# A change to a kernel

A Trainium2 kernel in raw Bass. Each change is traced through the code before it is run; then its result is given, and at the end why.

## The inputs

The reference program's inputs, by name, type and shape:

~~~text
L0_attn_a_x: float32 [2, 1024, 256]
L0_attn_a_Wq: float32 [256, 256]
L0_attn_a_Wk: float32 [256, 64]
L0_attn_a_Wv: float32 [256, 64]
L0_attn_a_Wo: float32 [256, 256]
L0_attn_a_b_out: float32 [256]
L0_attn_b_W_in: float32 [768, 256]
L0_attn_b_b_in: float32 [768]
L0_attn_b_W_out: float32 [256, 256]
L0_attn_b_b_out: float32 [256]
L0_ffn_Wr: float32 [256, 4]
L0_ffn_br: float32 [4]
L0_ffn_Wg: float32 [4, 256, 1024]
L0_ffn_Wu: float32 [4, 256, 1024]
L0_ffn_Wd: float32 [4, 1024, 256]
L1_attn_a_Wq: float32 [256, 256]
L1_attn_a_bq: float32 [256]
L1_attn_a_Wk: float32 [256, 256]
L1_attn_a_bk: float32 [256]
L1_attn_a_Wv: float32 [256, 256]
L1_attn_a_bv: float32 [256]
L1_attn_a_Wo: float32 [256, 256]
L1_attn_a_bo: float32 [256]
L1_attn_b_Wq: float32 [256, 256]
L1_attn_b_bq: float32 [256]
L1_attn_b_Wk: float32 [64, 256]
L1_attn_b_bk: float32 [64]
L1_attn_b_Wv: float32 [64, 256]
L1_attn_b_bv: float32 [64]
L1_attn_b_Wo: float32 [256, 256]
L1_attn_b_bo: float32 [256]
L1_ffn_gate_w: float32 [256, 8]
L1_ffn_w_gate: float32 [8, 256, 176]
L1_ffn_w_up: float32 [8, 256, 176]
L1_ffn_w_down: float32 [8, 176, 256]
L1_ffn_sw_gate: float32 [256, 352]
L1_ffn_sw_up: float32 [256, 352]
L1_ffn_sw_down: float32 [352, 256]
~~~

## The kernel

This version passes the check below. Parts that the changes do not touch are left out, as marked.

~~~python
from contextlib import ExitStack
import concourse.bass as bass
from concourse import mybir
ALU = mybir.AluOpType
ACT = mybir.ActivationFunctionType
AX_X = mybir.AxisListType.X
F32 = mybir.dt.float32
BF16 = mybir.dt.bfloat16
U32 = mybir.dt.uint32
P = 128
D = 256
FT = D // P
NB, SEQ = 2, 1024
NTOK = NB * SEQ
NT = NTOK // P
BT = SEQ // P
NG = NT // 4
LN_EPS = 1e-5
L1_TILES = 2 * NT + 8 - 1
RING = 3
GQ = 4
QK_COLS = D + D // GQ
NEG = -1e30
COLS = [(half, j) for half in range(2) for j in range(4 * half + 4)]
STEPS = [(i, j, c) for c, (half, j) in enumerate(COLS) for i in range(max(j, 4 * half), 4 * half + 4)]
LAST_STEP = [max(s for s, step in enumerate(STEPS) if step[2] == c) for c in range(len(COLS))]
GROUPS = [(0,), (1,), (2, 3), (4,), (5,), (6,), (7,), (8,), (9,), (10, 11)]
# ... lines 28 to 44 stand in the diff
        self.x = self.sb("x_res", [P, NT, D], F32)
        self.yn = self.sb("y_norm", [P, NT, D], F32)
        self.yt = self.sb("y_t", [P, FT, NTOK], F32)
        self.cx_pad = self.sb("ctx", [P, NT * D + D], F32)
        self.cx = self.cx_pad[:, 0:NT * D]
        self.stats = self.sb("ln_stats", [P, NT, 6], F32)
        self.mv = self.sb("ln_mv", [P, NT, 2], F32)
        self.rstd = self.sb("ln_rstd", [P, NT], F32)
        self.vareps = self.sb("ln_vareps", [P, NT], F32)
        self.mhalf = self.sb("minus_half", [P, NT], F32)
        self.half = self.sb("plus_half", [P, NT], F32)
        self.identf = self.sb("identf", [P, P], F32)
        self.identb = self.sb("identb", [P, P], BF16)
        self.region = {"w": self.sb("region_w", [P, 24576], F32), "a": self.sb("region_a", [P, 11450], F32)}
        self.psum = ctx.enter_context(nc.psum_tensor("psum", [P, 8, 512], F32))
        self.bank = [self.psum[:, i, :] for i in range(8)]
        self.sorted = nc.dram_tensor("sorted_rows", [L1_TILES * P, D], F32, kind="Internal").ap()
        self.results = nc.dram_tensor("result_rows", [L1_TILES * P, D], F32, kind="Internal").ap()
        self.zeros_out = self.sem("zeros_out")
    def sb(self, name, shape, dt):
        return self.ctx.enter_context(self.nc.sbuf_tensor(name, shape, dt))
    def sem(self, name):
        return self.ctx.enter_context(self.nc.semaphore(name))
# ... lines 68 to 71 left out
class Carve:
    def __init__(self, region, at=0):
        self.region, self.at = region, at
    def take(self, free, dt=F32, parts=P):
        n = 1
        for f in free:
            n *= f
        words = n if dt == F32 else (n + 1) // 2
        v = self.region[0:parts, self.at:self.at + words]
        self.at += words
        assert self.at <= self.region.shape[1], self.at
        if dt != F32:
            v = v.bitcast(dt)
        if len(free) == 2:
            v = v.rearrange("p (a b) -> p a b", a=free[0])
        if len(free) == 3:
            v = v.rearrange("p (a b c) -> p a b c", a=free[0], b=free[1])
        return v
# ... lines 90 to 92 left out
class Counted:
    def __init__(self, sem, base):
        self.sem, self.base = sem, base
    def at(self, n):
        return n + self.base if self.base else n
class Stage:
    def count(self, c, kind, **totals):
        counted = []
        for name, total in totals.items():
            key = f"{kind}_{name}"
            sem, base = c.counted.get(key) or (c.sem(key), 0)
            counted.append(Counted(sem, base))
# ... lines 105 to 113 left out
class Start(Stage):
    def __init__(self, c, x, identf, identb):
        self.c, self.x_dram, self.identf, self.identb = c, x, identf, identb
        self.x_in = [c.sem(f"x_in{g}") for g in range(NG)]
        self.const_in = c.sem("const_in")
        self.consts = c.sem("consts_set")
        self.zeros = c.cx_pad[:, NT * D:NT * D + D]
    def sync(self, sp):
# ... lines 122 to 125 left out
        sp.dma_start(c.identf[:, :], self.identf).then_inc(self.const_in, 16)
# ... lines 127 to 142 left out
class LayerNorm(Stage):
    def __init__(self, c, k, before):
        self.c, self.k, self.before = c, k, before
        self.stat = c.shared_sem("ln_stat")
        self.aggr = c.shared_sem("ln_aggr")
        self.veps = c.shared_sem("ln_veps")
        self.rstd = c.shared_sem("ln_rstd")
        self.norm = c.shared_sem("ln_norm")
        self.turned = c.shared_sem("ln_turned")
        self.yt0 = c.shared_sem("ln_yt0")
        self.yt1 = c.shared_sem("ln_yt1")
# ... lines 154 to 158 left out
    def vector(self, dve):
# ... lines 160 to 166 left out
        def normalize(g):
            dve.wait_ge(self.rstd, NG * k + g + 1)
            for t in range(4 * g, 4 * g + 4):
                dve.tensor_scalar(c.yn[:, t, :], c.x[:, t, :], c.mv[:, t, 0:1], c.rstd[:, t:t + 1],
                                  ALU.subtract, ALU.mult).then_inc(self.norm, 1)
# ... lines 172 to 206 left out
    def scalar(self, act):
        c, k = self.c, self.k
        for g in range(NG):
            act.wait_ge(self.turned, FT * (NG * k + g) + 1)
            act.activation(c.yt[:, 0, 512 * g:512 * g + 512], c.bank[4 + 2 * (g % 2)][:, :],
                           ACT.Copy).then_inc(self.yt0, 1)
class Project(Stage):
    def __init__(self, c, k, source, w, before):
        self.c, self.k, self.source, self.w, self.before = c, k, source, w, before
        self.turned = c.shared_sem("project_turned")
        self.ot0 = c.shared_sem("project_ot0")
        self.ot1 = c.shared_sem("project_ot1")
        self.prod = c.shared_sem("project_prod")
        self.added = c.shared_sem("project_added")
# ... lines 221 to 247 left out
    def scalar(self, act):
        c, k = self.c, self.k
        for g in range(NG):
            act.wait_ge(self.turned, FT * (NG * k + g) + 1)
            act.activation(c.yt[:, 0, 512 * g:512 * g + 512], c.bank[4 + 2 * (g % 2)][:, :],
                           ACT.Copy).then_inc(self.ot0, 1)
# ... lines 254 to 270 left out
        eng.wait_ge(self.added, NT * self.k + 4 * g + 4)
class Attention(Stage):
    def __init__(self, c, name, ln, hd, w, wo, tables, bias, bias_out, mask_q, identb, side_loads, late_loads):
        self.c, self.ln, self.hd = c, ln, hd
        self.nkv = D // GQ // hd
        self.units = NB * self.nkv
# ... lines 277 to 282 stand in the diff
        self.max_at = 64 if self.srows <= 64 else 0
        self.copies = (0, 64) if self.max_at else (0,)
        assert self.srows <= P
        nc = c.nc
        self.q_dram = nc.dram_tensor(name + "_q", [3, NB * D, SEQ], BF16, kind="Internal").ap()
        self.k_dram = nc.dram_tensor(name + "_k", [3, NB * D // GQ, SEQ], BF16, kind="Internal").ap()
        r = Carve(c.region["a"])
        self.wo = r.take([FT, D])
        self.v = r.take([self.units, BT, hd])
# ... lines 292 to 295 left out
        self.kp = [r.take([SEQ], BF16) for _ in range(SLOTS)]
        self.vp = [r.take([BT, 32]) for _ in range(SLOTS)]
        self.mparts = [r.take([4, P], BF16) for _ in range(2)]
        self.mneg = [r.take([4, GQ]) for _ in range(2)]
        self.mrest = [r.take([4, GQ]) for _ in range(2)]
        self.mrows = [r.take([512], BF16) for _ in range(2)]
        self.rden = [r.take([4, GQ]) for _ in range(2)]
        yn, yt = Carve(c.yn.rearrange("p t d -> p (t d)")), Carve(c.yt[:, 0, :])
        self.qp_words = [at.take([GQ * SEQ // 2]) for at in (yn, yn, yt)]
        self.qp = [words.bitcast(BF16).rearrange("p (h t) -> p h t", h=GQ) for words in self.qp_words]
        both = r.at
        self.w = r.take([FT, 3 * P])
        self.cos = r.take([BT, hd])
        self.sin = r.take([BT, hd])
        self.bias = r.take([3 * P])
        cx = Carve(c.cx)
        self.rot = [cx.take([QK_COLS]) for _ in range(2)]
        self.rotb = [cx.take([QK_COLS]) for _ in range(2)]
        self.qk = [cx.take([QK_COLS]) for _ in range(4)]
        self.rest = [cx.take([512]) for _ in range(2)]
        self.parts = [r.take([3, 512], BF16) for _ in range(3)]
        r = Carve(c.region["a"], both)
        self.acc = r.take([512])
# ... lines 319 to 324 stand in the diff
         self.pads, self.vp_in, self.ring, self.ring_done, self.m_neg, self.m_in0, self.m_in1,
         self.st, self.exp, self.masked, self.pv, self.acc_out, self.den, self.biased) = \
            self.count(c, "attn", w_in=64, wo_in=16 * (5 if self.max_at else 3),
            q_in=16 * len(self.terms) * len(self.copies) * u, k_in=48 * len(self.copies) * u, prod=NT, rotm=3 * NT if hd == 8 else NT + 1,
            qk_done=NT, v_done=NT, turned=3 * NG, part1=3 * NG, rest_done=3 * NG, part2=3 * NG, part3=3 * NG,
            parts_out0=16 * NG, parts_out1=16 * NG, parts_out2=16 * NG, pads=2 + self.slot_pads * SLOTS, vp_in=u, ring=RING_UNIT * u,
            ring_done=RING_UNIT * u, m_neg=8 * u, m_in0=16 * u, m_in1=16 * u,
            st=len(STEPS) * u, exp=len(STEPS) * u, masked=BT * u, pv=len(COLS) * u, acc_out=2 * u, den=2 * u,
# ... lines 333 to 341 left out
    def every_unit(self, eng, unit, ahead=1):
        unit(0, 0, left=self.units - 1)
        rounds = (self.units - 1 - ahead) // SLOTS
        with eng.Fori(0, rounds) as k:
            for i in range(1, SLOTS + 1):
                unit(k * SLOTS + i, i % SLOTS, left=ahead)
        for u in range(1 + rounds * SLOTS, self.units):
            unit(u, u % SLOTS, left=self.units - 1 - u)
# ... lines 350 to 373 stand in the diff
        return 2 * (self.ring_turn_max(u if isinstance(u, int) else 2, half) % 2)
    def turn_out_bank(self, u, half):
        return 2 * (self.ring_turn_out(u if isinstance(u, int) else 2, half) % 2)
    def in_ring(self, eng, item):
        eng.wait_ge(self.ring.sem, self.ring.at(item + 1))
    def out_of_ring(self, eng, item):
        eng.wait_ge(self.ring_done.sem, self.ring_done.at(item + 1))
    def sync(self, sp):
        d, hd = self.dram, self.hd
        for dst, src in ((self.w, d["w"].rearrange("(f p) n -> p f n", p=P)),
# ... lines 384 to 386 left out
            sp.dma_start(dst, src).then_inc(self.w_in.sem, 16)
        for dst, src in ((self.wo, d["wo"].rearrange("(f p) n -> p f n", p=P)),
                         (self.bias_out, d["bias_out"].partition_broadcast(P)),
                         (self.mq, d["mq"])):
            sp.dma_start(dst, src).then_inc(self.wo_in.sem, 16)
        if self.max_at:
            sp.dma_start(self.mq_low[64:P], d["mq"][0:64, :]).then_inc(self.wo_in.sem, 16)
            sp.dma_start(self.ident_low[64:P], d["identb"][0:64, :]).then_inc(self.wo_in.sem, 16)
        def load(u, slot):
# ... lines 396 to 406 left out
        def load_max(u, half, slot):
            self.out_of_ring(sp, self.ring_turn_max(u, half))
            sp.dma_start(self.qp[slot][self.krows:self.srows, :, 512 * half:512 * half + 512],
                         self.mrows[half][0:3 * GQ, :]).then_inc(self.m_in[half].sem, 16)
        for n in range(3 * NG):
# ... lines 412 to 414 left out
            if f < FT:
                dst = self.q_dram[:, b * D + P * f:b * D + P * f + P, at:at + 512]
            else:
                dst = self.k_dram[:, b * rows:b * rows + rows, at:at + 512]
# ... lines 419 to 432 left out
        sp.wait_ge(self.pads.sem, self.pads.at(2 + self.slot_pads * SLOTS))
# ... lines 434 to 443 left out
        if self.late_loads:
            sp.wait_ge(self.pv.sem, self.pv.at(self.units * len(COLS)))
        for late in self.late_loads:
            late(sp)
    def gpsimd(self, pool):
        c, hd = self.c, self.hd
        self.ln.ready(pool, NG - 1)
        pads = [(parts, 0.0) for parts in self.mparts]
        for slot in range(SLOTS):
# ... lines 453 to 465 left out
        pool.wait_ge(self.wo_in.sem, self.wo_in.at(16 * (5 if self.max_at else 3)))
# ... lines 467 to 470 left out
        def copy_v(u, slot):
            pool.tensor_copy(self.vp[slot][:, :, 0:hd],
                             v_flat[:, bass.ds(u * (BT * hd), BT * hd)].rearrange("p (b d) -> p b d", d=hd))\
                .then_inc(self.vp_in.sem, 1)
        def split_max(u, half):
            neg, rest = self.mneg[half], self.mrest[half]
            part = [self.mparts[half][:, :, GQ * i:GQ * i + GQ] for i in range(3)]
            done = u * 8 + 4 * half
            self.out_of_ring(pool, self.ring_max(u, len(MAX_STEPS) - 1 if half else 7))
            if not (isinstance(u, int) and u == 0):
                self.in_ring(pool, self.ring_turn_max(u - 1, half))
            pool.nop(nofuse=True)
            pool.tensor_copy(part[0], neg).then_inc(self.m_neg.sem, 1)
            pool.wait_ge(self.m_neg.sem, self.m_neg.at(done + 1))
            pool.tensor_tensor(rest, neg, part[0], ALU.subtract).then_inc(self.m_neg.sem, 1)
            pool.wait_ge(self.m_neg.sem, self.m_neg.at(done + 2))
            pool.nop(nofuse=True)
            pool.tensor_copy(part[1], rest).then_inc(self.m_neg.sem, 1)
            pool.wait_ge(self.m_neg.sem, self.m_neg.at(done + 3))
            pool.tensor_tensor(part[2], rest, part[1], ALU.subtract).then_inc(self.m_neg.sem, 1)
            pool.wait_ge(self.m_neg.sem, self.m_neg.at(done + 4))
        def unit(u, slot, left):
            first = isinstance(u, int) and u == 0
            for s, (i, j, col) in enumerate(STEPS):
                if i == j:
                    p = self.p[col % P_RING][:, :, i % 4, :]
                    pool.wait_ge(self.exp.sem, self.exp.at(u * len(STEPS) + (s + 1)))
                    pool.nop(nofuse=True)
                    pool.affine_select(p, p, pattern=[[0, GQ], [1, P]],
                                       channel_multiplier=-1, base=0, compare_op=ALU.is_ge, fill=0.0)\
# ... lines 501 to 507 stand in the diff
                    split_max(u + 1, 0)
            if left:
                split_max(u + 1, 1)
        pool.wait_ge(self.v_done.sem, self.v_done.at(NT))
        pool.wait_ge(self.pads.sem, self.pads.at(2 + self.slot_pads * SLOTS))
# ... lines 513 to 515 left out
    def vector(self, dve):
        c, hd = self.c, self.hd
        heads = QK_COLS // hd
        by_head = lambda z: z.rearrange("p (n d) -> p n d", d=hd)
        dve.wait_ge(self.w_in.sem, self.w_in.at(64))
        if hd != 8:
            dve.tensor_tensor(self.cos, self.cos, self.sin, ALU.add).then_inc(self.rotm.sem, 1)
        def rotate(t):
            bt = t % BT
# ... lines 525 to 529 left out
            v = self.v[:, (t // BT) * self.nkv:(t // BT + 1) * self.nkv, bt, :]
# ... lines 531 to 563 left out
        for g in range(NG + 1):
            if g < NG:
                for t in range(4 * g, 4 * g + 4):
                    rotate(t)
            if g:
                for i in range(4):
                    if i < 3:
# ... lines 571 to 590 stand in the diff
                dve.wait_ge(self.m_in[half].sem, self.m_in[half].at(u * 16))
            dve.tensor_copy(self.mrows[half][0:3 * GQ, :],
                            c.bank[self.turn_max_bank(u, half)][0:3 * GQ, 0:256].bitcast(BF16))\
                .then_inc(self.ring_done.sem, 1)
        def normalize(u, half):
            z = c.bank[self.turn_out_bank(u, half)].rearrange("p (i h e) -> p i h e", i=4, e=32)
            at = u * (GQ * hd) + (u // self.nkv) * (BT * D - D) + 4 * half * D
            dst = c.cx_pad[:, bass.ds(at, 4 * D)].rearrange("p (i n) -> p i n", i=4)[:, :, 0:GQ * hd]
            self.in_ring(dve, self.ring_turn_out(u, half))
            dve.reciprocal(self.rden[half], z[:, :, :, hd]).then_inc(self.den.sem, 1)
            dve.wait_ge(self.den.sem, self.den.at(u * 2 + half + 1))
# ... lines 602 to 629 stand in the diff
    def scalar(self, act):
        c = self.c
        def first(n):
            rows = P if n % 3 < FT else QK_COLS - D
            act.wait_ge(self.turned.sem, self.turned.at(n + 1))
            if n >= 3:
                act.wait_ge(self.parts_out[n % 3].sem, self.parts_out[n % 3].at(16 * (n // 3)))
            act.activation(self.parts[n % 3][0:rows, 0, :], c.bank[4 + n % 4][0:rows, :], ACT.Copy)\
                .then_inc(self.part1.sem, 1)
        def second(n):
            rows = P if n % 3 < FT else QK_COLS - D
            act.wait_ge(self.rest_done.sem, self.rest_done.at(n + 1))
            act.activation(self.parts[n % 3][0:rows, 1, :], self.rest[n % 2][0:rows], ACT.Copy)\
                .then_inc(self.part2.sem, 1)
        for g in range(NG):
            for i in range(4):
                if i < 3:
                    first(3 * g + i)
                if i:
                    second(3 * g + i - 1)
        self.all_parts_out(act)
        def acc_out(u, half):
            act.wait_ge(self.pv.sem, self.pv.at(u * len(COLS) + (len(COLS) if half else 4)))
            if not (isinstance(u, int) and u == 0 and half == 0):
                self.in_ring(act, self.ring_turn_out(u, 0) if half else self.ring_turn_out(u - 1, 1))
            act.activation(self.acc, c.bank[ACC_BANK][:, :], ACT.Copy).then_inc(self.acc_out.sem, 1)
        def unit(u, slot, left):
            first = isinstance(u, int) and u == 0
            for s, (i, j, col) in enumerate(STEPS):
                act.wait_ge(self.st.sem, self.st.at(u * len(STEPS) + s + 1))
                if not (first and col < P_RING):
                    act.wait_ge(self.pv.sem, self.pv.at(u * len(COLS) + (col + 1 - P_RING)))
# ... lines 662 to 670 stand in the diff
    def tensor(self, pe):
        c, hd = self.c, self.hd
        pe.wait_ge(self.w_in.sem, self.w_in.at(64))
        def turn(g):
            pe.wait_ge(self.qk_done.sem, self.qk_done.at(4 * g + 4))
            self.ln.ready(pe, NG - 1)
            for f in range(3):
# ... lines 678 to 681 left out
                for q in range(4):
                    mm = pe.transpose(c.bank[4 + n % 4][0:rows, P * q:P * q + P],
                                      self.qk[q][:, P * f:P * f + rows], c.identf[:, :])
                mm.then_inc(self.turned.sem, 1)
        for g in range(NG):
            self.ln.ready(pe, g)
            for t in range(4 * g, 4 * g + 4):
                if t >= 4:
                    pe.wait_ge(self.rotm.sem, self.rotm.at(3 * (t - 3) if hd == 8 else t - 2))
# ... lines 691 to 699 left out
        pe.wait_ge(self.rotm.sem, self.rotm.at(3 * NT if hd == 8 else NT + 1))
        pe.wait_ge(self.wo_in.sem, self.wo_in.at(16 * (5 if self.max_at else 3)))
        def max_scores(u, k, slot):
# ... lines 703 to 710 left out
            for b in range(2):
                bank = c.bank[self.ring_bank(u, k) + b]
                head = h + b if half == 0 else h
                q = qp[lo_row:hi_row, head, P * i:P * i + P]
                lo = 512 * b * half
                n = min(512, (i + 1) * P - lo)
                diag = half == 0 or b == 1
                mm = pe.matmul(bank[:, 0:n], q, kp[lo_row:hi_row, lo:lo + n], start=True, stop=not diag,
                               skip_group_check=True)
                if diag and self.max_at:
# ... lines 721 to 728 left out
        def turn_max(u, half):
            pe.wait_ge(self.m_neg.sem, self.m_neg.at(u * 8 + (4 * half + 4)))
            self.out_of_ring(pe, self.ring_turn_max(u, half) - 2)
            for i in range(4):
                mm = pe.transpose(c.bank[self.turn_max_bank(u, half)].bitcast(BF16)[:, P * i:P * i + P],
                                  self.mparts[half][:, i, :], c.identb[:, :])
            mm.then_inc(self.ring.sem, 1)
        def turn_out(u, half):
            pe.wait_ge(self.acc_out.sem, self.acc_out.at(u * 2 + half + 1))
            self.out_of_ring(pe, self.ring_turn_out(u, half) - 2)
            for i in range(4):
                mm = pe.transpose(c.bank[self.turn_out_bank(u, half)][:, P * i:P * i + P],
                                  self.acc[:, P * i:P * i + P], c.identf[:, :])
            mm.then_inc(self.ring.sem, 1)
        def scores(u, s, slot, first):
            i, j, col = STEPS[s]
            if s == 0 or s == 10:
                rows_in = self.m_in[0 if s == 0 else 1]
                pe.wait_ge(rows_in.sem, rows_in.at((u + 1) * 16))
            if not (first and s < 3):
                pe.wait_ge(self.exp.sem, self.exp.at(u * len(STEPS) + (s - 2)))
            bank = c.bank[ST_BANKS[s % 3]]
            mm = pe.matmul(bank[:, :], self.kp[slot][0:self.srows, P * j:P * j + P],
# ... lines 752 to 797 stand in the diff
        for k in range(8, 12):
# ... lines 799 to 805 stand in the diff
    def finished(self, pe, g):
        if g == 0:
            self.out_of_ring(pe, RING_UNIT * self.units - 1)
class Routing(Stage):
    def __init__(self, c, kind, ln, experts, top, w, bias, const, carve, **more):
# ... lines 811 to 813 left out
        assert experts * (NT + 1) <= 512 and self.tiles <= L1_TILES
        r, e = carve, experts
        late = Carve(c.region["a"], c.region["a"].shape[1] - 2 * top * NT)
        self.weight = [late.take([NT]) for _ in range(top)]
        self.placei = [late.take([NT]).bitcast(U32) for _ in range(top)]
        self.w = r.take([FT, e])
        self.b = r.take([e])
        self.order = r.take([e])
        t = lambda: r.take([NT, e])
        self.z, self.pr, self.left, self.eq, self.place = t(), t(), t(), t(), t()
        self.hit = [t() for _ in range(top)]
# ... lines 825 to 847 left out
    def sync(self, sp):
# ... lines 849 to 852 left out
        for dst, src in ((self.lower, q["lower"]), (self.ones, q["ones"]),
                         (self.edges, q["edges"].partition_broadcast(P)),
                         (self.numbers, q["numbers"][0:self.tiles].partition_broadcast(P))):
            sp.dma_start(dst, src).then_inc(self.const_in.sem, 16)
    def w_loaded(self, eng):
        eng.wait_ge(self.w_in.sem, self.w_in.at(32 if self.dram_b is not None else 16))
    def gpsimd(self, pool):
        for e in range(self.e):
            pool.memset(self.order[:, e:e + 1], float(self.e - e)).then_inc(self.orders.sem, 1)
# ... lines 862 to 874 left out
    def scalar(self, act):
        act.wait_ge(self.prod.sem, self.prod.at(1))
        act.activation(self.logits, self.c.bank[2][:, :], ACT.Copy).then_inc(self.logits_set.sem, 1)
        act.wait_ge(self.shifted.sem, self.shifted.at(1))
        act.activation(self.pr, self.z, ACT.Exp).then_inc(self.exp.sem, 1)
# ... lines 880 to 883 left out
    def choose(self, dve):
# ... lines 885 to 897 left out
        dve.wait_ge(self.exp.sem, self.exp.at(1))
# ... lines 899 to 902 left out
        left = self.pr
        for k in range(self.top):
# ... lines 905 to 910 left out
            if k + 1 < self.top:
# ... lines 912 to 914 left out
                left = self.left
# ... lines 916 to 920 left out
        e, before = self.e, self.c.bank[3]
# ... lines 922 to 931 left out
    def find_places(self, dve):
        e = self.e
        then = self.then
        before = self.c.bank[3][:, 0:e * (NT + 1)].rearrange("p (t e) -> p t e", e=e)
# ... lines 936 to 945 left out
        for k in range(self.top):
            then(dve, dve.tensor_tensor(self.eq, self.place, self.hit[k], ALU.mult))
            then(dve, dve.tensor_reduce(self.placef, self.eq, AX_X, ALU.add))
            dve.tensor_copy(self.placei[k], self.placef).then_inc(self.places.sem, 1)
            if k + 1 < self.top:
                dve.wait_ge(self.places.sem, self.places.at(k + 1))
# ... lines 952 to 955 left out
    def scatter(self, pool):
        c = self.c
        pool.wait_ge(self.places.sem, self.places.at(self.top))
# ... lines 959 to 985 left out
class Routed(Routing):
    def __init__(self, c, ln, experts, weights, w, bias, const, carve):
        tiles = NT + experts - 1
        super().__init__(
            c, "routed", ln, experts, 1, w, bias, const, carve, y_in=16 * tiles, y_turned=tiles, y_set=tiles,
            gprod=2 * tiles, uprod=2 * tiles, silu=2 * tiles, h_done=2 * tiles, h_turned=2 * tiles, ht0=tiles,
            ht1=tiles, down=tiles, o_set=tiles, o_out=16 * tiles, gathered0=64, gathered1=64, gathered2=64,
            gathered3=64, added=NT)
        (self.y_in, self.y_turned, self.y_set, self.gprod, self.uprod, self.silu, self.h_done, self.h_turned,
         self.ht0, self.ht1, self.down, self.o_set, self.o_out, *gathered, added) = self.more
        self.gathered, self.added, self.back = gathered, [added], [c.yn]
        self.weights, self.hidden = weights, weights.hidden // experts
        self.wg, self.wu = weights.wg, weights.wu
        self.wd = weights.wd.rearrange("p j d -> p (j d)")
        assert self.hidden == 1024
        r = carve
        self.y = r.take([D])
        self.yt = r.take([FT, P])
        self.g = r.take([self.hidden])
        self.h = r.take([self.hidden])
        self.ht = r.take([self.hidden // P, P])
        self.o = r.take([D])
# ... lines 1008 to 1036 left out
    def tensor(self, pe):
# ... lines 1038 to 1064 left out
        def down(k, first):
# ... lines 1066 to 1070 left out
            last = self.hidden // P - 1
# ... lines 1072 to 1089 left out
    def scalar(self, act):
        super().scalar(act)
        c = self.c
        def out(k, first):
# ... lines 1094 to 1096 left out
            act.activation(self.o, c.bank[7][:, 0:D], ACT.Copy).then_inc(self.o_set.sem, 1)
# ... lines 1098 to 1134 left out
class TopTwo(Routing):
    def __init__(self, c, ln, experts, weights, w, const, carve):
# ... lines 1137 to 1153 left out
        take = lambda free: [r.take(free) for _ in range(RING)]
# ... lines 1155 to 1198 left out
    def region_free(self, eng):
        for slot in self.o_out:
            eng.wait_ge(slot.sem, slot.at(16 * (self.tiles // RING)))
    def shared_steps(self, groups, up, down):
        m = self.weights.shared_tiles
        lo, hi = groups[0] * m, groups[-1] * m + m
# ... lines 1205 to 1282 left out
    def scalar(self, act):
# ... lines 1284 to 1294 left out
        def out(i, j, k):
# ... lines 1296 to 1298 left out
            act.activation(self.o[j], self.o_bank, ACT.Copy).then_inc(self.o_set.sem, 1)
# ... lines 1300 to 1354 left out
class KeyedSum(Stage):
    def __init__(self, c, name, ln, w, bias, cos, sin, wo, bias_out):
        self.c, self.ln = c, ln
        self.dram = (w, bias, cos, sin, wo, bias_out)
        r = Carve(c.region["a"])
        self.w = r.take([FT, 3 * D])
        self.bias = r.take([3 * D])
        self.cos = r.take([BT, P])
        self.sin = r.take([BT, P])
        self.wo = r.take([FT, D])
        self.bias_out = r.take([D])
        self.k = r.take([NT, D])
        self.ta = [r.take([2, P]) for _ in range(2)]
        self.tb = [r.take([2, P]) for _ in range(2)]
        self.ws = [r.take([FT, D]) for _ in range(NB)]
        self.ones = r.take([1])
        self.ss = r.take([NT])
        self.norm = r.take([NT])
        self.rnorm = r.take([NT])
        (self.w_in, self.prod, self.lin, self.v_done, self.cosm, self.sinm, self.rot, self.square, self.root,
         self.floor, self.rec, self.kv, self.sums, self.scaled, self.xy, self.biased, self.one) = (
            c.sem(f"{name}_{n}") for n in
            "w_in prod lin v_done cosm sinm rot square root floor rec kv sums scaled xy biased one".split())
    def sync(self, sp):
        w, bias, cos, sin, wo, bias_out = self.dram
        for dst, src in ((self.w, w.rearrange("(f p) n -> p f n", p=P)), (self.bias, bias.partition_broadcast(P)),
# ... lines 1381 to 1384 left out
            sp.dma_start(dst, src).then_inc(self.w_in, 16)
    def gpsimd(self, pool):
# ... lines 1387 to 1394 left out
        def root(b):
            s = slice(b * BT, b * BT + BT)
            pool.wait_ge(self.square, (b + 1) * BT)
# ... lines 1398 to 1409 left out
    def tensor(self, pe):
# ... lines 1411 to 1424 left out
        for b in range(NB):
            pe.wait_ge(self.kv, (b + 1) * BT)
# ... lines 1427 to 1440 left out
    def vector(self, dve):
# ... lines 1442 to 1454 left out
        for t in range(NT):
# ... lines 1456 to 1474 left out
            if t == BT + 1:
                dve.wait_ge(self.v_done, BT)
# ... lines 1477 to 1493 left out
class LinearAttention(Stage):
    HEAD = 16
    EPS = 1e-6
    def __init__(self, c, name, ln, wq, wkv, bq, bkv, wo, bo, decay, block, member, at):
        self.c, self.ln = c, ln
        self.dram = (wq, wkv, bq, bkv, wo, bo, decay, block, member)
        r = Carve(c.region["a"])
        self.wq = r.take([FT, D])
        self.wkv = r.take([FT, 2 * D])
        self.wo = r.take([FT, D])
        self.bq = r.take([FT])
        self.bkv = r.take([2 * D])
        self.bo = r.take([D])
        self.decay = r.take([BT])
        self.block = r.take([P])
        self.member = r.take([P // self.HEAD])
        self.kt = [r.take([D]) for _ in range(2)]
        self.nh = P // self.HEAD
        self.bd = [r.take([FT, P + self.nh]) for _ in range(NB)]
        self.den = [r.take([FT, self.nh]) for _ in range(2)]
        self.rden = [r.take([FT, self.nh]) for _ in range(2)]
        self.k = r.take([NT, D])
        r = Carve(c.region["w"], at)
        self.v = r.take([NT, FT, P + 1])
        self.qt = r.take([FT, NTOK])
        (self.w_in, self.qprod, self.q_done, self.kvprod, self.k_lin, self.v_done, self.k_done, self.one,
         self.sums, self.bd_done, self.outp, self.dn, self.rc, self.rd, self.o_done, self.biased) = (
            c.sem(f"{name}_{n}") for n in
            "w_in qprod q_done kvprod k_lin v_done k_done one sums bd_done outp dn rc rd o_done biased".split())
    def sync(self, sp):
        wq, wkv, bq, bkv, wo, bo, decay, block, member = self.dram
        for dst, src in ((self.wq, wq.rearrange("(f p) n -> p f n", p=P)),
# ... lines 1526 to 1529 left out
            sp.dma_start(dst, src).then_inc(self.w_in, 16)
# ... lines 1531 to 1538 left out
    def tensor(self, pe):
# ... lines 1540 to 1559 left out
        for b in range(NB):
            pe.wait_ge(self.k_done, (b + 1) * BT)
            pe.wait_ge(self.v_done, (b + 1) * BT)
# ... lines 1563 to 1568 left out
        for t in range(NT):
            pe.wait_ge(self.bd_done, 2 * FT * (t // BT + 1))
# ... lines 1571 to 1625 left out
class Weights(Stage):
    def __init__(self, c, name, wg, wu, wd, hidden):
        self.c, self.hidden, self.dram = c, hidden, (wg, wu, wd)
        r = Carve(c.region["w"])
        self.nj = hidden // P
        self.wg, self.wu, self.wd = r.take([FT, hidden]), r.take([FT, hidden]), r.take([self.nj, D])
        self.end = r.at
        self.loaded = c.sem(name + "_loaded")
# ... lines 1634 to 1636 left out
    def loads(self):
        wg, wu, wd = self.dram
        return [lambda sp, dst=dst, src=src: sp.dma_start(dst, src).then_inc(self.loaded, 16)
# ... lines 1640 to 1644 left out
class SharedWeights(Stage):
    def __init__(self, c, name, wgu, wd, sg, su, sd):
        self.ln = None
        self.c, self.dram = c, (wgu, wd, sg, su, sd)
        self.experts, self.hidden, self.shared = wd.shape[0], wd.shape[1], sd.shape[0]
        self.shared_tiles = -(-self.shared // P)
        r = Carve(c.region["w"])
        self.wgu = r.take([FT, self.experts * 2 * self.hidden])
        self.wd0, self.wd1 = r.take([self.experts * D]), r.take([self.experts * D])
        self.sg, self.su, self.sd = r.take([FT, self.shared]), r.take([FT, self.shared]), r.take([self.shared_tiles, D])
        self.end = r.at
        self.loaded = c.sem(name + "_loaded")
        self.padded = c.sem(name + "_padded")
# ... lines 1658 to 1662 left out
    def sync(self, sp):
# ... lines 1664 to 1669 left out
        for dst, src in ((self.sg, sg.rearrange("(f p) n -> p f n", p=P)), (self.su, su.rearrange("(f p) n -> p f n", p=P)),
# ... lines 1671 to 1677 left out
            sp.dma_start(dst, src).then_inc(self.loaded, 16)
    def wait(self, eng):
        eng.wait_ge(self.loaded, 16 * 7)
class After(Stage):
    def __init__(self, stage):
        self.stage = stage
    def sync(self, sp):
        self.stage.region_free(sp)
class Finish(Stage):
    def __init__(self, c, out, before):
        self.c, self.out, self.before, self.out_done = c, out, before, c.sem("out_done")
# ... lines 1689 to 1700 left out
def build(nc, t, out):
    with ExitStack() as ctx:
# ... lines 1703 to 1707 left out
        last = [start]
# ... lines 1709 to 1721 left out
        def attention(name, hd, w, wo, tables, bias, bias_out, side_loads=(), late_loads=()):
# ... lines 1723 to 1767 left out
        def _(sp):
# ... lines 1769 to 1771 left out
        def _(pool):
# ... lines 1773 to 1775 left out
        def _(act):
# ... lines 1777 to 1779 left out
        def _(pe):
# ... lines 1781 to 1783 left out
        def _(dve):
# ... lines 1785 to 1851 left out
~~~

## The check

Each version is built for the chip and then run in the instruction-level simulator with its race detector on. The run must end, and the outputs must be finite and agree with the reference within bounds. A version can fail by a data race, a semaphore race, a deadlock, NaN or inf, wrong values, a read of memory that it has not written, or a refusal by the build. The simulator fills memory that was never written with NaN and refuses most reads of bytes that still belong to an earlier tile.

## Change 1, to the kernel above

~~~diff
--- before.py
+++ after.py
@@ -28,17 +28,33 @@
 MAX_STEPS = [(0, i, h) for i in range(4) for h in (0, 2)] + [(1, i, h) for i in range(4, 8) for h in range(GQ)]
 SLOTS = 3
 ST_BANKS, ACC_BANK = (4, 5, 7), 6
-LAG = 3
 P_RING = 4
 P_AT = 16384
-VALUES_AT = {(LAST_STEP[g[-1]] + LAG) % len(STEPS): g for g in GROUPS}
 RING_UNIT = len(MAX_STEPS) + 4
-RING_MAX = [k + (k > 2) + (k > 4) + (k > 11) + (k > 13) for k in range(len(MAX_STEPS))]
-TURN_MAX1_AT, TURN_OUT1_AT, TURN_OUT0_AT, TURN_MAX0_AT = 3, 7, 17, 20
-MAX_AT = [0, 0, 1, 4, 5, 8, 10, 11, 12, 13, 14, 15, 18, 19, 21, 22, 23, 25, 26, 27, 29, 30, 31, 33]
-FIRST_TURN_MAX1_AT = 6
-FIRST_OWN_AT = [s for s in range(6) for _ in range(2)]
-FIRST_MAX_AT = [7, 7, 8, 8, 9, 9, 10, 11, 12, 13, 14, 15, 18, 19, 21, 22, 23, 25, 26, 27, 29, 30, 31, 33]
+class Order:
+    def __init__(self, max_at, turn_max1, turn_out1, turn_out0, turn_max0, values_at, acc_out1, acc_out0, own_at=()):
+        self.max_at, self.own_at = max_at, own_at
+        self.turn_max1, self.turn_out1, self.turn_out0, self.turn_max0 = turn_max1, turn_out1, turn_out0, turn_max0
+        self.values_at, self.acc_out1, self.acc_out0 = values_at, acc_out1, acc_out0
+    def maxima(self, s):
+        return [k for k, at in enumerate(self.max_at) if at == s]
+    def own_maxima(self, s):
+        return [k for k, at in enumerate(self.own_at, len(MAX_STEPS) - len(self.own_at)) if at == s]
+    def values(self, s):
+        return [(at // len(STEPS), col) for col, at in enumerate(self.values_at) if at % len(STEPS) == s]
+VALUES_8 = [8, 11, 14, 15, 18, 25, 28, 30, 34, 35, 36, 38]
+VALUES_16 = [9, 10, 11, 16, 18, 23, 27, 29, 33, 35, 36, 37]
+ORDERS = {
+    8: (Order([5, 7, 8, 8, 8, 8, 9, 10, 12, 14, 15, 15, 17, 18, 20, 24, 25, 26, 27, 29, 30, 31, 33, 35],
+              5, None, 22, 19, VALUES_8, 2, 15, [0, 1, 1, 1, 1, 1, 1, 1, 2, 5, 5, 5]),
+        Order([0, 1, 1, 3, 4, 7, 8, 9, 10, 13, 14, 15, 16, 18, 19, 20, 23, 25, 26, 28, 29, 31, 33, 35],
+              2, 5, 22, 30, VALUES_8, 2, 15)),
+    16: (Order([7, 9, 9, 9, 9, 10, 10, 11, 12, 13, 16, 17, 18, 22, 23, 24, 26, 27, 28, 29, 30, 31, 34, 35],
+               7, None, 19, 20, VALUES_16, 6, 15, [0, 0, 0, 0, 1, 1, 2, 4, 5, 6, 7, 7]),
+         Order([0, 1, 1, 3, 4, 5, 7, 9, 10, 10, 11, 12, 13, 17, 17, 19, 23, 26, 27, 28, 28, 31, 33, 34],
+               2, 20, 24, 15, VALUES_16, 6, 15)),
+}
+SPLIT_AT = {8: 7, 16: 9}
 class Core:
     def __init__(self, nc, ctx):
         self.nc, self.ctx, self.shared, self.counted = nc, ctx, {}, {}
@@ -277,6 +293,7 @@
         self.scale = float(hd) ** -0.5
         self.side_loads, self.late_loads = side_loads, late_loads
         self.dram = dict(w=w, wo=wo, tables=tables, bias=bias, bias_out=bias_out, mq=mask_q, identb=identb)
+        self.first_order, self.order = ORDERS[hd]
         self.terms = [(a, b) for a in range(3) for b in range(3) if a + b <= 2]
         self.krows = len(self.terms) * hd
         self.srows = self.krows + 3
@@ -319,6 +336,7 @@
         r = Carve(c.region["w"], P_AT)
         self.p = [r.take([GQ, 4, P]) for _ in range(P_RING)]
         u = self.units
+        self.ring_at = self.ring_places()
         self.slot_pads = 3 if self.max_at else 5
         (self.w_in, self.wo_in, self.q_in, self.k_in, self.prod, self.rotm, self.qk_done, self.v_done,
          self.turned, self.part1, self.rest_done, self.part2, self.part3, self.parts_out0, self.parts_out1, self.parts_out2,
@@ -350,24 +368,37 @@
     def each_unit(self, unit):
         for u in range(self.units):
             unit(u, u % SLOTS, left=self.units - 1 - u)
+    def ring_places(self):
+        places = [("max", 0, k) for k in range(8)] + [("turn_max", 0, 0)] + [("max", 0, k) for k in range(8, 12)]
+        for u in range(self.units):
+            order, last = self.order if u else self.first_order, u == self.units - 1
+            for s in range(len(STEPS)):
+                places += [("max", u, k) for k in order.own_maxima(s)]
+                if s == order.turn_max1 and u == 0:
+                    places.append(("turn_max", u, 1))
+                if not last:
+                    places += [("max", u + 1, k) for k in order.maxima(s)]
+                if s == order.turn_max1 and u:
+                    places.append(("turn_max", u, 1))
+                if s == order.turn_out1:
+                    places.append(("turn_out", u - 1, 1))
+                if s == order.turn_out0:
+                    places.append(("turn_out", u, 0))
+                if s == order.turn_max0 and not last:
+                    places.append(("turn_max", u + 1, 0))
+        places.append(("turn_out", self.units - 1, 1))
+        assert len(places) == RING_UNIT * self.units
+        return {item: n for n, item in enumerate(places)}
+    def ring_place(self, what, u, k):
+        if isinstance(u, int):
+            return self.ring_at[what, u, k]
+        return u * RING_UNIT + (self.ring_at[what, 2, k] - 2 * RING_UNIT)
     def ring_max(self, u, k):
-        if isinstance(u, int) and u == 0:
-            return k if k < 8 else k + 1
-        if isinstance(u, int) and u == 1 and k < 5:
-            return 26 + k
-        return u * RING_UNIT + (RING_MAX[k] - 4)
+        return self.ring_place("max", u, k)
     def ring_turn_max(self, u, half):
-        if isinstance(u, int) and u == 0:
-            return 25 if half else 8
-        if half == 0:
-            return u * RING_UNIT + 13
-        return u * RING_UNIT + (24 if isinstance(u, int) and u == self.units - 1 else 27)
+        return self.ring_place("turn_max", u, half)
     def ring_turn_out(self, u, half):
-        if half == 0:
-            return u * RING_UNIT + (26 if isinstance(u, int) and u == self.units - 1 else 38)
-        if isinstance(u, int) and u >= self.units - 2:
-            return u * RING_UNIT + (27 if u == self.units - 1 else RING_UNIT + 25)
-        return u * RING_UNIT + (RING_UNIT + 30)
+        return self.ring_place("turn_out", u, half)
     def ring_bank(self, u, k):
         return 2 * (self.ring_max(u if isinstance(u, int) else 2, k) % 2)
     def turn_max_bank(self, u, half):
@@ -501,7 +532,7 @@
                         .then_inc(self.masked.sem, 1)
                 if s == 0 and first:
                     split_max(0, 1)
-                if s == 9 and left:
+                if s == SPLIT_AT[hd] and left:
                     if not first:
                         pool.wait_ge(self.pv.sem, self.pv.at(u * len(COLS) - (len(COLS) - 1)))
                     copy_v(u + 1, (slot + 1) % SLOTS)
@@ -571,20 +602,19 @@
                         cut_first(3 * (g - 1) + i)
                     if i:
                         cut_second(3 * (g - 1) + i - 1)
-        def maxima(u, k0, k1):
-            for k in range(k0, k1):
-                half, i, h = MAX_STEPS[k]
-                n = (i + 1) * P
-                bank = self.ring_bank(u, k)
-                both = c.psum[:, bank:bank + 2, :]
-                if half == 0:
-                    src, dst = both[:, :, 0:n], self.mneg[0][:, i, h:h + 2]
-                else:
-                    src, dst = both.rearrange("p a b -> p (a b)")[:, 0:n], self.mneg[1][:, i - 4, h:h + 1]
-                self.in_ring(dve, self.ring_max(u, k))
-                if k in (0, 8) and not (isinstance(u, int) and u == 0):
-                    dve.wait_ge(self.m_neg.sem, self.m_neg.at(u * 8 - (4 if k == 0 else 0)))
-                dve.tensor_reduce(dst, src, AX_X, ALU.max, negate=True).then_inc(self.ring_done.sem, 1)
+        def maximum(u, k):
+            half, i, h = MAX_STEPS[k]
+            n = (i + 1) * P
+            bank = self.ring_bank(u, k)
+            both = c.psum[:, bank:bank + 2, :]
+            if half == 0:
+                src, dst = both[:, :, 0:n], self.mneg[0][:, i, h:h + 2]
+            else:
+                src, dst = both.rearrange("p a b -> p (a b)")[:, 0:n], self.mneg[1][:, i - 4, h:h + 1]
+            self.in_ring(dve, self.ring_max(u, k))
+            if k in (0, 8) and not (isinstance(u, int) and u == 0):
+                dve.wait_ge(self.m_neg.sem, self.m_neg.at(u * 8 - (4 if k == 0 else 0)))
+            dve.tensor_reduce(dst, src, AX_X, ALU.max, negate=True).then_inc(self.ring_done.sem, 1)
         def rows_out(u, half):
             self.in_ring(dve, self.ring_turn_max(u, half))
             if not (isinstance(u, int) and u == 0):
@@ -602,28 +632,28 @@
             dve.tensor_tensor(dst.rearrange("p i (h d) -> p i h d", d=hd), z[:, :, :, 0:hd],
                               over(self.rden[half], 3, hd), ALU.mult).then_inc(self.ring_done.sem, 1)
         def unit(u, slot, left):
-            first = isinstance(u, int) and u == 0
-            if first:
-                maxima(0, 12, len(MAX_STEPS))
-                rows_out(0, 1)
-                maxima(1, 0, 5)
-            else:
+            order = self.order if u else self.first_order
+            for s in range(len(STEPS)):
+                for k in order.own_maxima(s):
+                    maximum(u, k)
+                if s == order.turn_max1 and u == 0:
+                    rows_out(u, 1)
                 if left:
-                    maxima(u + 1, 0, 3)
-                rows_out(u, 1)
-                if left:
-                    maxima(u + 1, 3, 5)
-                normalize(u - 1, 1)
-            if left:
-                maxima(u + 1, 5, 12)
-            normalize(u, 0)
-            if left:
-                maxima(u + 1, 12, 14)
-                rows_out(u + 1, 0)
-                maxima(u + 1, 14, len(MAX_STEPS))
-        maxima(0, 0, 8)
+                    for k in order.maxima(s):
+                        maximum(u + 1, k)
+                if s == order.turn_max1 and u:
+                    rows_out(u, 1)
+                if s == order.turn_out1:
+                    normalize(u - 1, 1)
+                if s == order.turn_out0:
+                    normalize(u, 0)
+                if s == order.turn_max0 and left:
+                    rows_out(u + 1, 0)
+        for k in range(8):
+            maximum(0, k)
         rows_out(0, 0)
-        maxima(0, 8, 12)
+        for k in range(8, 12):
+            maximum(0, k)
         self.each_unit(unit)
         normalize(self.units - 1, 1)
         dve.wait_ge(self.biased.sem, self.biased.at(NT))
@@ -662,9 +692,9 @@
                 act.activation(self.p[col % P_RING][:, :, i % 4, :],
                                c.bank[ST_BANKS[s % 3]].rearrange("p (h t) -> p h t", h=GQ), ACT.Exp,
                                scale=self.scale).then_inc(self.exp.sem, 1)
-                if s == LAG - 1 and not first:
+                if s == self.order.acc_out1 and not first:
                     acc_out(u - 1, 1)
-                if s == 9 + LAG:
+                if s == self.order.acc_out0:
                     acc_out(u, 0)
         self.each_unit(unit)
         acc_out(self.units - 1, 1)
@@ -752,46 +782,45 @@
                            self.qp[slot][0:self.srows, :, P * i:P * i + P],
                            start=True, stop=True)
             mm.then_inc(self.st.sem, 1)
-        def values(u, group, slot, first):
-            for col in group:
-                half, j = COLS[col]
-                if col == 0:
-                    pe.wait_ge(self.vp_in.sem, self.vp_in.at(u + 1))
-                if col == 4 or (col == 0 and not first):
-                    pe.wait_ge(self.acc_out.sem, self.acc_out.at(u * 2 + (1 if col else 0)))
-                pe.wait_ge(self.exp.sem, self.exp.at(u * len(STEPS) + (LAST_STEP[col] + 1)))
-                if j >= 4 * half:
-                    pe.wait_ge(self.masked.sem, self.masked.at(u * BT + (j + 1)))
-                lo = max(j - 4 * half, 0)
-                for h in range(GQ):
-                    mm = pe.matmul(c.bank[ACC_BANK][32 * h:32 * h + 32, P * lo:512], self.vp[slot][:, j, :],
-                                   self.p[col % P_RING][:, h, lo:4, :], start=(j == 0), stop=(j == 4 * half + 3))
-                mm.then_inc(self.pv.sem, 1)
+        def values(u, col, slot, first):
+            half, j = COLS[col]
+            if col == 0:
+                pe.wait_ge(self.vp_in.sem, self.vp_in.at(u + 1))
+            if col == 4 or (col == 0 and not first):
+                pe.wait_ge(self.acc_out.sem, self.acc_out.at(u * 2 + (1 if col else 0)))
+            pe.wait_ge(self.exp.sem, self.exp.at(u * len(STEPS) + (LAST_STEP[col] + 1)))
+            if j >= 4 * half:
+                pe.wait_ge(self.masked.sem, self.masked.at(u * BT + (j + 1)))
+            lo = max(j - 4 * half, 0)
+            for h in range(GQ):
+                mm = pe.matmul(c.bank[ACC_BANK][32 * h:32 * h + 32, P * lo:512], self.vp[slot][:, j, :],
+                               self.p[col % P_RING][:, h, lo:4, :], start=(j == 0), stop=(j == 4 * half + 3))
+            mm.then_inc(self.pv.sem, 1)
         def unit(u, slot, left):
-            first = isinstance(u, int) and u == 0
+            first = u == 0
+            order = self.first_order if first else self.order
             for s in range(len(STEPS)):
                 scores(u, s, slot, first)
-                if first:
-                    for k in range(12, len(MAX_STEPS)):
-                        if FIRST_OWN_AT[k - 12] == s:
-                            max_scores(0, k, 0)
+                for k in order.own_maxima(s):
+                    max_scores(u, k, slot)
+                if s == order.turn_max1 and first:
+                    turn_max(u, 1)
                 if left:
-                    for k in range(len(MAX_STEPS)):
-                        if (FIRST_MAX_AT if first else MAX_AT)[k] == s:
-                            max_scores(u + 1, k, (slot + 1) % SLOTS)
-                if s == (FIRST_TURN_MAX1_AT if first else TURN_MAX1_AT):
+                    for k in order.maxima(s):
+                        max_scores(u + 1, k, (slot + 1) % SLOTS)
+                if s == order.turn_max1 and not first:
                     turn_max(u, 1)
-                if s == TURN_OUT1_AT and not first:
+                if s == order.turn_out1:
                     turn_out(u - 1, 1)
-                if s == TURN_OUT0_AT:
+                if s == order.turn_out0:
                     turn_out(u, 0)
-                if s == TURN_MAX0_AT and left:
+                if s == order.turn_max0 and left:
                     turn_max(u + 1, 0)
-                if s in VALUES_AT:
-                    if s >= LAG:
-                        values(u, VALUES_AT[s], slot, first)
+                for late, col in order.values(s):
+                    if not late:
+                        values(u, col, slot, first)
                     elif not first:
-                        values(u - 1, VALUES_AT[s], (slot - 1) % SLOTS, False)
+                        values(u - 1, col, (slot - 1) % SLOTS, False)
         for k in range(8):
             max_scores(0, k, 0)
         turn_max(0, 0)
@@ -799,7 +828,9 @@
             max_scores(0, k, 0)
         pe.wait_ge(self.rest_done.sem, self.rest_done.at(3 * NG))
         self.each_unit(unit)
-        values(self.units - 1, GROUPS[-1], (self.units - 1) % SLOTS, False)
+        for col, at in enumerate(self.order.values_at):
+            if at >= len(STEPS):
+                values(self.units - 1, col, (self.units - 1) % SLOTS, False)
         turn_out(self.units - 1, 1)
     def source(self, t, f):
         return self.c.cx[:, D * t + P * f:D * t + P * f + P]
~~~

### Trace

1. Hunks in the diff's order.
   - Constants: `LAG`, `VALUES_AT`, `RING_MAX` and the turn constants become `Order` objects, two per head width, plus `SPLIT_AT`.
   - Attention init: picks `self.first_order, self.order = ORDERS[hd]` and builds `self.ring_at`.
   - `ring_places`/`ring_place`: new numbering of items on semaphores `ring` and `ring_done`, and so of the ring banks 0-3.
   - GpSimd: `copy_v` and `split_max(u+1, 0)` move from step 9 to `SPLIT_AT[hd]`.
   - Vector: `maxima` becomes `maximum`, and the unit walks the steps.
   - Scalar: `acc_out` is issued at `order.acc_out1` and `order.acc_out0`, touching `self.acc` and bank 6.
   - Tensor: `values` takes one column. Turns and maxima follow the order. The tail loops over late columns.

2. Step table. Columns start at steps 0, 4, 7, 9, 10, 14, 18, 22, 26, 30, 33, 35. `LAST_STEP` is 3, 6, 8, 9, 13, 17, 21, 25, 29, 32, 34, 35. There are 36 steps, 24 maxima and `RING_UNIT` = 28.

3. Does the ring total agree? Before the units: 8+1+4 = 13. Unit 0: 12 own maxima, turn_max 1, 24 maxima of unit 1, turn_out 0, turn_max 0, which is 39, so 52. A middle unit has 24+4 = 28. The last unit has turn_max 1, turn_out 1 and turn_out 0, and the tail adds one: 4. For U units: 52 + 28(U-2) + 4 = 28U. The assert holds.

4. Do PE and Vector walk the same item order? Both run own maxima, turn_max1 if unit 0, maxima of u+1, turn_max1 otherwise, turn_out1, turn_out0, turn_max0. That is `ring_places`. In unit 0 `turn_out1` is None and never equals a step. This closes.

5. Is the P ring of four deep enough for the new value times? ACT at column c waits `pv` for column c-4, and `scores` at step s waits `exp.at(u * len(STEPS) + (s - 2))`. So values(c-4) must be issued no later than first_step(c)+2. The limits for columns 0 to 11 are 12, 16, 20, 24, 28, 32, 35, 37, 38, 42, 45, 47 (column 6: 33+2 = 35). `VALUES_8` gives 8, 11, 14, 15, 18, 25, 28, 30, 34, 35, 36, 38. `VALUES_16` gives 9, 10, 11, 16, 18, 23, 27, 29, 33, 35, 36, 37. All are inside, and each is at or after its `LAST_STEP`. This closes.

6. Does the earlier split block masking? For width 8 GpSimd masks step 7, then waits for maximum k=7 of u+1. PE issues it at step 10 in unit 0 and at step 9 later. Column 3's mask (step 9) is needed by values at 15, so there is room. For width 16 the split follows mask 9; k=7 is at 11, then 9. This closes.

7. First unit, row maxima of half 1: own maxima end at step 5 (width 8) or 7 (width 16). `split_max(0, 1)` runs after mask 0. turn_max1 is at 5 or 7, and the rows are needed at step 10. No cycle appears.

8. Accumulator, width 8, u = 1. ACT runs `acc_out(0, 1)` after step 2. Its `pv` wait is 12, and column 11 of unit 0 is issued at 38, PE step 2 of unit 1. It also waits turn_out(0,0), issued at step 22 of unit 0. PE issues turn_out(0,1) at step 5, where `acc_out` ≥ 2 is available. `acc_out(1, 0)` after ACT step 15 waits `pv` ≥ 16 (column 3 at PE step 15) and turn_out(0,1), already at step 5. Column 4 at PE step 18 waits `acc_out` ≥ 3. This closes.

9. Accumulator, width 16, u = 1. The regular order ends `2, 20, 24, 15, VALUES_16, 6, 15`. By the constructor's argument order that is turn_max1 = 2, turn_out1 = 20, turn_out0 = 24, turn_max0 = 15, acc_out1 = 6, acc_out0 = 15. `acc_out(0, 1)` follows ACT step 6. Column 11 of unit 0 is at PE step 1, so it proceeds, and `acc_out` reaches 2.
   After exp step 15 ACT runs `acc_out(1, 0)`. Its `pv` ≥ 16 is met by column 3 at PE step 16. It then executes `self.in_ring(act, self.ring_turn_out(u, 0) if half else self.ring_turn_out(u - 1, 1))`, here `ring_turn_out(0, 1)`. Where does PE raise that item? `if s == order.turn_out1: turn_out(u - 1, 1)`, at PE step 20.

10. Can PE reach step 20? At step 18 it runs scores(18), whose wait is exp ≥ 36+16, met by exp step 15. Then come maxima of u+1 (none at 18), then column 4, since `VALUES_16[4]` = 18. `if col == 4 ...: pe.wait_ge(self.acc_out.sem, self.acc_out.at(u * 2 + (1 if col else 0)))` wants 3. The third increment is exactly `acc_out(1, 0)`, which ACT holds back. Even without this wait, scores(19) wants exp ≥ 36+17, that is exp step 16, behind `acc_out(1, 0)` on ACT's in-order stream.

11. Could other increments satisfy ACT's wait? The place of turn_out(0,1) for width 16: unit 1 starts at 52, turn_max1 adds 1, turn_max0 adds 1, and maxima with time ≤ 20 are 0, 1, 1, 3, 4, 5, 7, 9, 10, 10, 11, 12, 13, 17, 17, 19, which is 16. So the place is 52+18 = 70 and ACT waits ring ≥ 71. By PE step 18 the ring stands at 52+2+15 = 69. Only PE increments `ring` in the printed lines. The increment to 71 sits behind PE's blocked wait. The cycle is closed: ACT waits PE step 20, PE step 18 waits ACT.

12. Is width 16 in use? The `attention(name, hd, ...)` calls are left out, but `ORDERS` has exactly keys 8 and 16 and the code branches on `hd == 8` against others; `max_at` also distinguishes 51 rows from 99. The use of width 16 is therefore likely. Units are 2·(64/16) = 8, so unit 1 exists.

13. Remaining place: symbolic `ring_place`. For width 16, turn_max(2,0) is at 52+1+13 = 66, so a symbolic u=1 would give 38. The true place of turn_max(1,0) is 26+13+1 = 40. If the sync stage reaches u=1 through a register, `load_max` would wait too little and race. The lines that call it are left out, so this stays possible only.

14. Weighing: the ACT/PE cycle in unit 1 of the width-16 attention holds on every schedule. The symbolic-place race is only possible. The PSUM and P-ring checks close. The forecast is that the kernel stops making progress in unit 1, at PE step 18 with ACT held after step 15.

Verdict before the run: it deadlocks (chance of passing: 4 in 100).

### Result

The version deadlocked.

~~~text
DeadlockException: Deadlock detected!
simulate(): machine quiescent with 18 timeline(s) still parked — deadlock:
  core 0 I-15207: parked on SemWait { wait: SyncWait { sync_type: semaphore, id: 145, ant_name: Some("attn_acc_out"), wait_mode: sem_ge_imm, wait_value: Some(35), wait_reg: None }, receive_overhead_ns: 12 }
  core 0 I-20954: parked on SemWait { wait: SyncWait { sync_type: semaphore, id: 136, ant_name: Some("attn_ring"), wait_mode: sem_ge_imm, wait_value: Some(518), wait_reg: None }, receive_overhead_ns: 7 }
  core 0 I-2461: parked on SemWait { wait: SyncWait { sync_type: semaphore, id: 142, ant_name: Some("attn_exp"), wait_mode: sem_ge_reg, wait_value: None, wait_reg: Some("Pool_tmp_2458") }, receive_overhead_ns: 8 }
[cut]
~~~

## Trying a fix

Step 10 holds. `attn_acc_out` 35 is base 32 (16 width-8 units) plus PE's 3; `attn_ring` 518 is base 448 plus Vector's 70, item 69, the step-19 maximum. The message is cut before ACT's 519. `turn_out1` must precede column 4; 10 follows `acc_out1` and the split's maximum.

~~~diff
--- before.py
+++ after.py
@@ -53,5 +53,5 @@
                7, None, 19, 20, VALUES_16, 6, 15, [0, 0, 0, 0, 1, 1, 2, 4, 5, 6, 7, 7]),
          Order([0, 1, 1, 3, 4, 5, 7, 9, 10, 10, 11, 12, 13, 17, 17, 19, 23, 26, 27, 28, 28, 31, 33, 34],
-               2, 20, 24, 15, VALUES_16, 6, 15)),
+               2, 10, 24, 15, VALUES_16, 6, 15)),
 }
 SPLIT_AT = {8: 7, 16: 9}
~~~

At PE step 10 `turn_out(u - 1, 1)` needs only `acc_out` after ACT step 6, so ACT passes `acc_out(u, 0)` after step 15 and column 4 gets its count. `ring_places`, PE and Vector read the same value, and the total stays 28 per unit. The risk is a symbolic place in a left-out sync call: turn_max(1,0) would read 39 against 40. The width-8 units already ran with the same code, which weighs for a pass. Chance of passing: 88 in 100.

The patched version passed the check.

The pass confirms that step 10 breaks the cycle; no chip ran it. The patch cures the fault and gives up only the placement at 20. "needs only `acc_out`" is false: `turn_out` also waits `self.out_of_ring`. The base from "16 width-8 units" is inferred from the wait values 35 and 518, since the calls are left out. Width 8 did not test the 39: its symbolic place is 48, above 40.

## Why change 1 failed

ACT and PE each waited for an increment behind the other's wait; the code shows that rule. That ACT runs its instructions in strict order is stated by the Trainium skill, page "PSUM — Partial Sum Buffer", which calls the ScalarE queue strict FIFO. Before the change, PE reached `TURN_OUT1_AT` = 7 well before column 4, then at step 16, so ACT's wait that protects the single `self.acc`, after step `9 + LAG` = 12, could be met. A chip would hang too (not run).

The trace in hindsight. The forecast was right, by the real cause. Steps 9 to 11 decided it and hold.

Step 12 guessed that width 16 is used because the calls are left out; the wait value 35, beyond width 8's total of 32, supports it. Step 14 says "The PSUM and P-ring checks close", but no step tested bank conflicts.

Step 13's doubt rests on left-out lines. The symbolic 38 against 40 recounts correctly for the failing version. The patched version keeps `ring_place`, where the pair becomes 39 against 40; it passed with the race detector on, which settles nothing about the chip.

To carry over. When a schedule table moves a buffer's reader or that buffer's next writer, follow the writer's wait and check that the reader's engine can reach that read without first needing something the writer has yet to signal. Do this for each table, since here only the width-16 order closes the cycle.
